# A change to a kernel

A Trainium2 kernel in raw Bass. Each change is traced through the code before it is run; then its result is given, and at the end why.

## The inputs

From the reference program:

~~~python
kernel_name = 'mk_gnn_preln_d4_gnn_r8_a297b7'
~~~

The reference program's inputs, by name, type and shape:

~~~text
x: float32 [6250, 128]
src: int32 [106250]
dst: int32 [106250]
edge_attr_128: float32 [106250, 128]
edge_attr_64: float32 [106250, 64]
L0_gnn_We: float32 [64, 128]
L0_gnn_be: float32 [128]
L0_gnn_W1: float32 [128, 128]
L0_gnn_b1: float32 [128]
L0_gnn_W2: float32 [128, 128]
L0_gnn_b2: float32 [128]
L0_gnn_gamma: float32 [128]
L0_gnn_beta: float32 [128]
L0_gnn_eps: float32 []
L1_gnn_W: float32 [128, 256]
L1_gnn_b: float32 [128]
L2_gnn_W_l: float32 [128, 128]
L2_gnn_b_l: float32 [128]
L2_gnn_W_r: float32 [128, 128]
L2_gnn_b_r: float32 [128]
L2_gnn_W_e: float32 [128, 128]
L2_gnn_att: float32 [8, 16]
L2_gnn_b_att: float32 [128]
L2_gnn_W1: float32 [128, 512]
L2_gnn_b1: float32 [512]
L2_gnn_W2: float32 [512, 128]
L2_gnn_b2: float32 [128]
L2_gnn_g1: float32 [128]
L2_gnn_be1: float32 [128]
L2_gnn_g2: float32 [128]
L2_gnn_be2: float32 [128]
L3_gnn_W1: float32 [128, 128]
L3_gnn_att_src1: float32 [4, 32]
L3_gnn_att_dst1: float32 [4, 32]
L3_gnn_b1: float32 [128]
L3_gnn_W2: float32 [128, 128]
L3_gnn_att_src2: float32 [1, 128]
L3_gnn_att_dst2: float32 [1, 128]
L3_gnn_b2: float32 [128]
~~~

## The kernel

This version passes the check below. Parts that the changes do not touch are left out, as marked.

~~~python
from collections import namedtuple
from contextlib import ExitStack
import concourse.bass as bass
import concourse.mybir as mybir
import numpy as np
F32 = mybir.dt.float32
I32 = mybir.dt.int32
ALU = mybir.AluOpType
ACT = mybir.ActivationFunctionType
AX = mybir.AxisListType.X
DVE = mybir.EngineType.DVE
SP = mybir.EngineType.SP
P = 128
D = 128
N = 6250
E = 106250
TPG = 4
GE = TPG * P
# ... lines 19 to 35 left out
AROUND = 16
# ... lines 37 to 50 left out
class At:
    def __init__(self, i, base, unroll=UNROLL):
        self.i, self.base, self.unroll = i, base, unroll
    def back(self, k):
        return At(self.i, self.base - k, self.unroll)
    def times(self, n, add=0):
        c = n * self.base + add
        return c if self.i is None else self.i * (n * self.unroll) + c
    def uses(self, slots, n=1):
        c = n * (self.base // slots + 1)
        return c if self.i is None else self.i * (n * (self.unroll // slots)) + c
    def nth(self, j=1, n=1):
        c = n * (self.base // 2) + j
        return c if self.i is None else self.i * n + c
    def slot(self, slots):
        return self.base % slots
    def exists(self):
        return self.i is not None or 0 <= self.base < G
    def batch(self):
        c = self.base // BATCH
        return c if self.i is None else self.i * (self.unroll // BATCH) + c
    def half(self):
        return self.base // BATCH % 2
    def closes(self, place):
        return self.exists() and self.base % BATCH == place
def within(nc, i, low, high):
    return nc.s_assert_within(i, low, high, skip_runtime_bounds_check_because="the loop's own bounds")
def sweep(nc, eng, first, steady, steady_end, last, emit):
    rounds = (steady_end + 1 - steady) // UNROLL
    for s in range(first, steady):
        emit(At(None, s))
    with eng.Fori(0, rounds) as i:
        i = within(nc, i, 0, rounds - 1)
        for j in range(UNROLL):
            emit(At(i, steady + j))
    for s in range(steady + rounds * UNROLL, last + 1):
        emit(At(None, s))
def sweep16(nc, eng, last, emit, first=AROUND):
    rounds = (G - first) // AROUND
    for t in range(first):
        emit(At(None, t, AROUND))
    with eng.Fori(0, rounds) as i:
        i = within(nc, i, 0, rounds - 1)
        for j in range(AROUND):
            emit(At(i, first + j, AROUND))
    for t in range(G, last + 1):
        emit(At(None, t, AROUND))
def chunk_of(t, off):
    n = t.base - off
    c = At(t.i, n // STEPS - BEHIND, AROUND // STEPS)
# ... lines 101 to 114 left out
def chunks(nc, eng, stages):
# ... lines 116 to 119 left out
    together(At(None, 0, 2))
    together(At(None, 1, 2), At(None, 2, 2))
    rounds = (CH - 3) // 2
    with eng.Fori(0, rounds) as i:
        i = within(nc, i, 0, rounds - 1)
        together(At(i, 3, 2), At(i, 4, 2))
def skewed(nc, eng, parts, stages):
    order = sorted(stages, key=lambda stage: (stage[1], -stage[0]))
# ... lines 128 to 133 left out
    for n in range(first):
        together(At(None, n, 2))
    with eng.Fori(0, rounds) as i:
        i = within(nc, i, 0, rounds - 1)
        together(At(i, first, 2))
        together(At(i, first + 1, 2))
    for n in range(first + 2 * rounds, CH + parts - 1):
        together(At(None, n, 2))
def wait_past(eng, sem, at, n, add):
    v = at.times(n, add)
    if at.i is not None or v > 0:
        eng.wait_ge(sem, v)
# ... lines 146 to 200 left out
        last = pe.transpose(out(b), source(b), ident[0:rows, 0:rows])
    return last
def piece(b):
    return slice(b * P, (b + 1) * P)
def node_phase(nc, name, ctx):
    def tile(part, shape, dt=F32):
        return ctx.enter_context(nc.sbuf_tensor(f"{name}_{part}", shape, dt))[:]
    return tile
def first_phase(nc, io, sb):
# ... lines 210 to 213 left out
    loads = [
# ... lines 215 to 219 left out
        (sb.L0_We, io.L0_We), (sb.L0_W1, io.L0_W1), (sb.L0_W2, io.L0_W2),
# ... lines 221 to 235 left out
        def tile(name, shape, dt=F32):
            return ctx.enter_context(nc.sbuf_tensor(f"setup_{name}", shape, dt))[:]
# ... lines 238 to 240 left out
        before = tile("before", [P, T], I32)
# ... lines 242 to 260 left out
        psum = sb.psum
        norm = LayerNorm(tile, "ln", s.ln, s.root)
        h = tile("h", [P, 2, TPG, D])
        bank = [psum[:, 6 + k, :] for k in range(2)]
# ... lines 265 to 406 left out
def edge_sweep(nc, io, sb, layer, narrow):
    W, WINDOWS = (NARROW, 1) if narrow else (P, TPG)
    AHEAD = 4 if narrow else 2
    H = {0: 0, 1: 1, 2: 8, 3: 4, 4: 1}[layer]
    soft = layer >= 2
    attr = {0: io.ea64T, 2: io.ea128T}.get(layer)
# ... lines 413 to 418 left out
    names = "onehot distance edge_term term_read relued scattered window_copied window_T order".split()
    if soft:
        names += ("onehotT_psum onehotT leaky logits logits_lane running lanes maxima_psum factor_log factor "
                  "factor_psum factor_copied shifted weights message").split()
    keeps = narrow and layer == 0
    s = sems(nc, phase, *names, "rel", gathered=8, attr=AHEAD, dst_rows=AHEAD, starts=AHEAD, onehot_out=8)
    rows_read = s.message if soft else s.term_read if layer == 0 else s.scattered
    with ExitStack() as ctx:
        def tile(name, shape, dt=F32):
            return ctx.enter_context(nc.sbuf_tensor(f"{phase}_{name}", shape, dt))[:]
        rel = sb.rel_group
        rows = tile("rows", [P, 8, TPG, width])
        onehot = tile("onehot", [P, 8, TPG, W])
        window = tile("window", [W, WINDOWS, D + H])
        if attr is not None:
            attrs = tile("attrs", [attr.shape[0], AHEAD, GE])
# ... lines 435 to 437 left out
        if layer == 2:
            distance = tile("distance", [P, TPG, W])
            one = tile("one", [P, 1])
            growth = tile("growth", [H, 2])
            relued = tile("relued", [P, 2, TPG, D])
        if soft:
            onehotT = tile("onehotT", [W, 2, GE])
            dst_rows = tile("dst_rows", [W, AHEAD, WINDOWS, dst_width])
            starts = tile("seg_starts", [H, AHEAD, GE + 1])
# ... lines 447 to 454 left out
        TERMS = 2 if narrow else 1
        term_bank = [sb.psum[:, k % TERMS, :] for k in range(2)]
# ... lines 457 to 465 left out
        with nc.Block() as block:
            @block.sync
            def _(sp):
                def store_onehot(g):
                    sp.wait_ge(s.onehot, g.times(1, 1))
                    sp.dma_start(io.onehots[bass.ds(g.times(1), 1)].rearrange("a p n -> (a p) n"),
                                 onehot[:, g.slot(8)].rearrange("p t w -> p (t w)")).then_inc(s.onehot_out[g.slot(8)], 16)
                def load(g):
# ... lines 474 to 476 left out
                    if layer != 1:
                        wait_past(sp, s.edge_term, g, 1, 1 - AHEAD)
                    if attr is not None:
                        sp.dma_start(attrs[:, g.slot(AHEAD), :], attr[:, bass.ds(g.times(GE), GE)]).then_inc(s.attr[g.slot(AHEAD)], 16)
                    if soft:
# ... lines 482 to 484 left out
                        for t in range(WINDOWS):
                            sp.dma_start(dst_rows[:, g.slot(AHEAD), t, :], dst_table[bass.ds(at[t], W), :]).then_inc(s.dst_rows[g.slot(AHEAD)], 16)
                        wait_past(sp, s.lanes, g, 1, 1 - AHEAD)
                        sp.dma_start(starts[:, g.slot(AHEAD), :],
                                     io.starts[0:1, bass.ds(g.times(GE), GE + 1)].rearrange("a n -> (a n)").partition_broadcast(H)).then_inc(s.starts[g.slot(AHEAD)], 16)
# ... lines 490 to 492 left out
                if keeps:
                    for g in range(G - 3, G):
                        store_onehot(At(None, g))
# ... lines 496 to 507 left out
            def _(act):
                def step(t):
                    g = t
                    if g.exists() and soft:
                        act.wait_ge(s.onehotT_psum, g.times(1, 1))
                        wait_past(act, s.edge_term, g, 1, -1)
                        act.activation(onehotT[:, g.slot(2)], onehotT_bank, ACT.Copy).then_inc(s.onehotT, 1)
                    g = t.back(3)
                    if g.exists() and soft:
                        act.wait_ge(s.shifted, g.times(1, 1))
                        wait_past(act, s.scattered, g, 1, -1)
                        act.activation(message[:, g.slot(2), :, D:D + H], shifted[:, g.slot(2)], ACT.Exp).then_inc(s.weights, 1)
                    g = t.back(4)
                    if g.exists():
                        act.wait_ge(s.scattered, g.times(1, 1))
# ... lines 523 to 525 left out
                    if g.exists() and layer == 0:
                        act.wait_ge(s.term_read, g.times(1, 1))
                        wait_past(act, s.scattered, g, 1, -1)
                        act.activation(message[:, g.slot(2)], term[:, g.slot(2)], ACT.Relu).then_inc(s.relued, 1)
# ... lines 530 to 535 left out
                    g = At(t.i, t.base + 1)
                    if g.exists() and layer == 2:
                        if g.base == 0:
                            act.wait_ge(s.order, FIRST)
                        wait_past(act, s.onehot, g, 1, 0)
                        wait_past(act, s.scattered, g, 1, -7)
# ... lines 542 to 547 left out
                        act.activation(onehot[:, g.slot(8)], distance, ACT.Relu, scale=-1.0, bias=one).then_inc(s.onehot, 1)
# ... lines 549 to 560 left out
                    if g.exists() and layer == 2:
                        act.wait_ge(s.edge_term, g.times(1, 1))
                        wait_past(act, s.term_read, g, 1, -1)
                        act.activation(relued[:, g.slot(2)].rearrange("p t n -> p (t n)"), term_bank[g.slot(2)], ACT.Relu, scale=0.8).then_inc(s.relued, 1)
# ... lines 565 to 568 left out
            def _(pe):
                def step(t):
# ... lines 571 to 578 left out
                    if g.exists() and soft:
                        pe.wait_ge(s.onehot, g.times(1, 1))
                        wait_past(pe, s.onehotT, g, 1, 0)
                        settle(pe)
                        for k in range(TPG):
                            last = pe.transpose(onehotT_bank[:, piece(k)], onehot[:, g.slot(8), k], sb.ident)
                        last.then_inc(s.onehotT_psum, 1)
                    g = t.back(4)
                    if g.exists():
                        wait_past(pe, s.window_copied, g, 1, 0)
                        pe.wait_ge(s.onehot, g.times(1, 1))
                        if soft:
                            pe.wait_ge(s.message, g.times(1, 1))
                        elif layer == 0:
                            pe.wait_ge(s.relued, g.times(1, 1))
                        else:
                            pe.wait_ge(s.gathered[g.slot(8)], g.uses(8, 16 * TPG))
                        for k in range(TPG):
                            what = rows[:, g.slot(8), k, :] if layer == 1 else message[:, g.slot(2), k, :]
                            last = pe.matmul(window_bank[:, 0 if narrow else k, :], onehot[:, g.slot(8), k], what,
                                             start=not narrow or k == 0, stop=not narrow or k == TPG - 1)
                        last.then_inc(s.scattered, 1)
                    g = t
                    if g.exists() and layer != 1:
                        wait_past(pe, s.term_read, g, 1, 1 - TERMS)
                        if attr is not None:
                            pe.wait_ge(s.attr[g.slot(AHEAD)], g.uses(AHEAD, 16))
                        if layer == 2:
                            pe.wait_ge(s.gathered[g.slot(8)], g.uses(8, 16 * TPG))
                        if soft:
                            pe.wait_ge(s.dst_rows[g.slot(AHEAD)], g.uses(AHEAD, 16 * WINDOWS))
                            pe.wait_ge(s.onehotT, g.times(1, 1))
                        for k in range(TPG):
                            out = term_bank[g.slot(2)][:, k * TERM:(k + 1) * TERM]
                            if attr is not None:
                                last = pe.matmul(out, attrs[:, g.slot(AHEAD), piece(k)], sb.L0_We if layer == 0 else sb.L2_We,
# ... lines 615 to 617 left out
                            if soft:
                                last = pe.matmul(out, onehotT[:, g.slot(2), piece(k)],
                                                 dst_rows[:, g.slot(AHEAD), 0 if narrow else k, dst_width - TERM:dst_width],
                                                 start=attr is None, stop=True)
                        last.then_inc(s.edge_term, 1)
# ... lines 623 to 647 left out
            def _(v):
# ... lines 649 to 669 left out
                def step(t):
# ... lines 671 to 691 left out
                    def onehots(g):
                        wait_past(v, s.scattered, g, 1, -7)
                        if keeps and g.base >= 8:
                            v.wait_ge(s.onehot_out[g.slot(8)], g.back(8).uses(8, 16))
                        v.tensor_tensor(onehot[:, g.slot(8)], sb.iota[:, 0:W].unsqueeze(1).broadcast_to([P, TPG, W]),
                                        rel[:, bass.ds(g.times(TPG), TPG)].unsqueeze(2).broadcast_to([P, TPG, W]), ALU.is_equal).then_inc(s.onehot, 1)
                    g = t.back(3)
                    if g.exists() and soft:
                        v.wait_ge(s.factor_psum, g.times(1, 1))
                        wait_past(v, s.weights, g, 1, -1)
                        v.tensor_tensor(shifted[:, g.slot(2)], logits[:, g.slot(2)], maxima_bank.rearrange("p (t h) -> p t h", t=TPG),
                                        ALU.subtract).then_inc(s.shifted, 1)
                    if At(t.i, t.base + 1).exists() and layer != 2:
                        onehots(At(t.i, t.base + 1))
# ... lines 706 to 709 left out
                    if g.exists() and layer == 0:
                        v.wait_ge(s.edge_term, g.times(1, 1))
                        v.wait_ge(s.gathered[g.slot(8)], g.uses(8, 16 * TPG))
                        wait_past(v, s.relued, g, 1, -1)
                        v.tensor_tensor(term[:, g.slot(2)], term_bank[g.slot(2)].rearrange("p (t n) -> p t n", t=TPG), rows[:, g.slot(8)], ALU.add).then_inc(s.term_read, 1)
                    if g.exists() and soft and layer != 2:
                        v.wait_ge(s.edge_term, g.times(1, 1))
                        v.wait_ge(s.gathered[g.slot(8)], g.uses(8, 16 * TPG))
                        wait_past(v, s.logits, g, 1, 0)
                        v.tensor_tensor(linear, term_bank[g.slot(2)][:, 0:TPG * H].rearrange("p (t h) -> p t h", t=TPG),
                                        rows[:, g.slot(8), :, D:D + H], ALU.add).then_inc(s.term_read, 1)
                    g = t.back(2)
                    if g.exists() and soft:
                        v.wait_ge(s.logits_lane, g.times(1, 1))
                        v.wait_ge(s.starts[g.slot(AHEAD)], g.uses(AHEAD, 16))
                        wait_past(v, s.factor_log, g, 1, 0)
                        before = running[:, 1 - g.slot(2), GE - 1:GE]
                        v.tensor_tensor_scan(running[:, g.slot(2)], starts[:, g.slot(AHEAD), 0:GE], lane_bank[0:H], before,
                                             ALU.add, ALU.max).then_inc(s.running, 1)
                    g = t.back(1)
                    if g.exists() and layer == 2:
                        v.wait_ge(s.relued, g.times(1, 1))
                        wait_past(v, s.logits, g, 1, -1)
                        v.scalar_tensor_tensor(term[:, g.slot(2)], term_bank[g.slot(2)].rearrange("p (t n) -> p t n", t=TPG), 0.2, relued[:, g.slot(2)],
                                               ALU.mult, ALU.add).then_inc(s.term_read, 1)
                    if g.exists() and soft and layer != 2:
                        v.wait_ge(s.term_read, g.times(1, 1))
# ... lines 737 to 739 left out
                    if g.exists() and soft:
                        v.wait_ge(s.running, g.times(1, 1))
                        wait_past(v, s.maxima_psum, g, 1, -1)
                        v.tensor_tensor_scan(maxima[:, g.slot(2), ::-1], starts[:, g.slot(AHEAD), GE:0:-1], running[:, g.slot(2), ::-1],
                                             NEG, ALU.add, ALU.max).then_inc(s.lanes, 1)
                    g = t.back(3)
                    if g.exists() and soft:
                        v.wait_ge(s.weights, g.times(1, 1))
                        wait_past(v, s.scattered, g, 1, -1)
# ... lines 749 to 752 left out
                    if g.exists() and soft and layer != 2:
                        v.wait_ge(s.lanes, g.times(1, 1))
                        wait_past(v, s.factor, g, 1, -1)
                        v.tensor_scalar(factor_log[:, g.slot(2):g.slot(2) + 1], running[:, 1 - g.slot(2), GE - 1:GE], maxima[:, g.slot(2), 0:1], 0.0,
                                        ALU.subtract, ALU.min).then_inc(s.factor_log, 1)
                    g = t.back(1)
                    if g.exists() and layer == 2:
                        v.wait_ge(s.term_read, g.times(1, 1))
                        v.tensor_tensor(term[:, g.slot(2)], term[:, g.slot(2)], sb.L2_att.unsqueeze(1).broadcast_to([P, TPG, D]), ALU.mult).then_inc(s.leaky, 1)
                    if g.exists() and layer == 2:
                        v.wait_ge(s.leaky, g.times(1, 1))
                        wait_past(v, s.shifted, g, 1, -1)
                        v.tensor_reduce(logits[:, g.slot(2)], term[:, g.slot(2)].rearrange("p t (h c) -> p t h c", h=H), AX, ALU.add).then_inc(s.logits, 1)
                if not narrow:
                    v.wait_ge(s.rel, 16)
                sweep(nc, v, -1, 7, G - 2, G + 4, step)
    phase_end(nc, s)
class MlpNodes:
    def __init__(self, nc, io, sb, tile, banks):
        self.io, self.sb = io, sb
        self.up_bank, self.down_bank = banks
        self.s = sems(nc, "nodes0", "scale", "mean_var", "var", "root", "rstd", "bn_scale", "bn_shift", in_=2, up=2, mid=2, down=2, out=2, stats=2)
        self.one_eps = tile("one_eps", [P, 1])
        self.h_in = tile("h_in", [P, 2, CN])
        self.mid = tile("mid", [P, 2, CN])
        self.stat = tile("stat", [P, NCH, 6])
        self.mean_var = tile("mean_var", [P, 2])
        self.std = tile("std", [P, 1])
    def combine(self, v, c):
        k, s = c.slot(2), self.s
        freed(v, s.up, c)
        v.scalar_tensor_tensor(self.h_in[:, k], self.sb.hT[:, chunk_nodes(c)], self.one_eps, self.sb.sums[:, chunk_nodes(c)],
                               ALU.mult, ALU.add).then_inc(s.in_[k], 1)
    def up(self, pe, c, t):
        k, s = c.slot(2), self.s
        pe.wait_ge(s.in_[k], c.nth())
        passed(pe, s.mid, c)
        settle(pe)
        pe.matmul(self.up_bank[:, 0:CN], self.sb.L0_W1, self.h_in[:, k], start=True, stop=True).then_inc(s.up[k], 1)
    def relu(self, act, c, t):
        k, s = c.slot(2), self.s
        act.wait_ge(s.up[k], c.nth())
        freed(act, s.down, c)
        act.activation(self.mid[:, k], self.up_bank[:, 0:CN], ACT.Relu, bias=self.sb.L0_b1).then_inc(s.mid[k], 1)
    def down(self, pe, c, t):
        k, s = c.slot(2), self.s
        pe.wait_ge(s.mid[k], c.nth())
        passed(pe, s.out, c)
        settle(pe)
        pe.matmul(self.down_bank[:, 0:CN], self.sb.L0_W2, self.mid[:, k], start=True, stop=True).then_inc(s.down[k], 1)
    def out(self, act, c, t):
        k, s = c.slot(2), self.s
        act.wait_ge(s.down[k], c.nth())
        act.wait_ge(s.in_[k], c.nth())
        settle(act)
        act.activation(self.sb.sums[:, chunk_nodes(c)], self.down_bank[:, 0:CN], ACT.Identity, bias=self.sb.L0_b2).then_inc(s.out[k], 1)
    def statistics(self, v, c, t):
        k, s = c.slot(2), self.s
        v.wait_ge(s.out[k], c.nth())
        passed(v, s.out, c)
        settle(v)
        v.bn_stats(self.stat[:, bass.ds(c.times(1), 1), :].rearrange("p c s -> p (c s)"), self.sb.sums[:, bass.ds(c.times(SN), SN)]).then_inc(s.stats[k], 1)
    def batch_norm(self, v):
        s, sb = self.s, self.sb
        v.wait_ge(s.stats[0], NCH - NCH // 2)
        v.wait_ge(s.stats[1], NCH // 2)
        v.bn_aggr(self.mean_var, self.stat.rearrange("p c s -> p (c s)")).then_inc(s.mean_var, 1)
        v.wait_ge(s.mean_var, 1)
        v.tensor_scalar(self.std, self.mean_var[:, 1:2], LN_EPS, None, ALU.add).then_inc(s.var, 1)
        v.wait_ge(s.root, 1)
        v.reciprocal(self.std, self.std).then_inc(s.rstd, 1)
        v.wait_ge(s.rstd, 1)
        v.tensor_tensor(sb.bn_scale, self.std, sb.L0_gamma, ALU.mult).then_inc(s.bn_scale, 1)
        v.wait_ge(s.bn_scale, 1)
        v.tensor_tensor(sb.bn_shift, sb.bn_scale, self.mean_var[:, 0:1], ALU.mult).then_inc(s.bn_shift, 1)
        v.wait_ge(s.bn_shift, 1)
        v.tensor_tensor(sb.bn_shift, sb.L0_beta, sb.bn_shift, ALU.subtract).then_inc(s.bn_shift, 1)
    def take_root(self, act):
        act.wait_ge(self.s.var, 1)
        act.activation(self.std, self.std, ACT.Sqrt).then_inc(self.s.root, 1)
# ... lines 833 to 839 stand in the diff
        def tile(name, shape, dt=F32):
# ... lines 841 to 847 stand in the diff
        nodes = MlpNodes(nc, io, sb, tile, [sb.psum[:, k, :] for k in (2, 3)])
        with nc.Block() as block:
            @block.sync
            def _(sp):
# ... lines 852 to 858 stand in the diff
                                 onehot[:, g.slot(8)].rearrange("p t w -> p (t w)")).then_inc(s.onehot_out[g.slot(8)], 16)
                def step(t):
                    if t.back(3).exists():
# ... lines 862 to 867 stand in the diff
            @block.gpsimd
            def _(pool):
                for g in range(G):
                    k = g % AROUND
                    if g >= AROUND:
                        pool.wait_ge(s.term_read, g + 1 - AROUND)
                    for t in range(TPG):
                        pool.indirect_dma_start(rows[:, k, t, :], None, io.table0[0:NCH * CN],
                                                bass.IndirectOffsetOnAxis(sb.sources[:, g * TPG + t:g * TPG + t + 1], 0)).then_inc(s.gathered[k], 16)
            @block.scalar
            def _(act):
                def step(t):
                    g = t.back(1)
                    if g.exists():
                        act.wait_ge(s.term_read, g.times(1, 1))
                        act.activation(term[:, g.slot(4)], term[:, g.slot(4)], ACT.Relu).then_inc(s.relued, 1)
                    node_steps(act, t, (2, nodes.relu), (4, nodes.out))
                sweep16(nc, act, LAST, step, 4 * AROUND)
# ... lines 886 to 897 stand in the diff
                    pe.wait_ge(s.relued, g.times(1, 1))
                    wait_past(pe, s.order, g, 1, -1)
                    settle(pe)
                    for b in range(TPG):
# ... lines 902 to 908 stand in the diff
                    node_steps(pe, t, (1, nodes.up), (3, nodes.down))
                sweep16(nc, pe, LAST, step, 4 * AROUND)
            @block.vector
            def _(v):
                v.tensor_scalar(nodes.one_eps, sb.L0_eps, 1.0, None, ALU.add).then_inc(nodes.s.scale, 1)
                v.memset(sb.sums, 0.0).then_inc(s.cleared, 1)
                v.wait_ge(s.cleared, 1)
                v.wait_ge(nodes.s.scale, 1)
                loaded = {}
                def column(t, g):
                    if t.i is None:
                        _, at = nc.values_load_multi_w_load_instructions(sb.window_row[0:1, bass.ds(g.times(TPG), 1)], engines=[DVE], min_val=0, max_val=N,
                                                                         skip_runtime_bounds_check_because=BOUND)
                        return at[0]
                    if t.base % BATCH == 0:
                        row = sb.window_row[0:1, bass.ds(g.times(TPG), BATCH * TPG)].rearrange("a (g t) -> a g t", t=TPG)[:, :, 0]
                        _, at = nc.values_load_multi_w_load_instructions(row, engines=[DVE], min_val=0, max_val=N,
                                                                         skip_runtime_bounds_check_because=BOUND)
                        for k in range(BATCH):
                            loaded[t.base + k] = at[k]
                    return loaded[t.base]
                def onehots(g):
                    if g.back(8).exists():
                        v.wait_ge(s.scattered, g.back(8).times(1, 1))
                        v.wait_ge(s.onehot_out[g.slot(8)], g.back(8).uses(8, 16))
                    v.tensor_tensor(onehot[:, g.slot(8)], sb.iota[:, 0:W].unsqueeze(1).broadcast_to([P, TPG, W]),
                                    sb.rel_group[:, bass.ds(g.times(TPG), TPG)].unsqueeze(2).broadcast_to([P, TPG, W]), ALU.is_equal).then_inc(s.onehot, 1)
                def add_rows(g):
                    v.wait_ge(s.edge_term, g.times(1, 1))
                    v.wait_ge(s.gathered[g.slot(AROUND)], g.uses(AROUND, 16 * TPG))
                    wait_past(v, s.scattered, g, 1, -3)
                    v.tensor_tensor(term[:, g.slot(4)], term_bank[g.slot(4)].rearrange("p (t n) -> p t n", t=TPG), rows[:, g.slot(AROUND)], ALU.add).then_inc(s.term_read, 1)
                def add(t, g):
                    columns = sb.sums[:, bass.ds(column(t, g), W)]
                    v.wait_ge(s.scattered, g.times(1, 1))
                    wait_past(v, s.order, g, 1, 0)
                    v.tensor_tensor(columns, columns, window[g.slot(2)], ALU.add).then_inc(s.order, 1)
                def combine(v, c, t):
                    g = t.back(STEPS + 1)
                    if t.i is None and g.base >= G:
                        g = At(None, G - 1, AROUND)
                    v.wait_ge(s.order, g.times(1, 1))
                    nodes.combine(v, c)
                def step(t):
                    if t.exists():
                        onehots(t)
                        add_rows(t)
                    if t.back(4).exists():
                        add(t, t.back(4))
                    node_steps(v, t, (0, combine), (5, nodes.statistics))
                sweep16(nc, v, LAST, step, 4 * AROUND)
                nodes.batch_norm(v)
    phase_end(nc, tuple(s) + tuple(nodes.s))
class MeanNodes:
    def __init__(self, nc, io, sb, tile, banks):
        self.io, self.sb = io, sb
        self.own_bank, self.sum_bank, self.flip_bank, self.proj_bank = banks
        self.s = sems(nc, "nodes1", staged=2, products=2, degree=2, alone=2, inverse=2, mean=2, own=2, summed=2, x_new=2,
                      stats=2, mean_var=2, var=2, root=2, rstd=2, shift=2, h=2, flipped=2, kept=2, copied=2, proj=2, rows=2, stored=2)
        self.h_in = tile("h_in", [P, 2, CN])
        self.sum_in = tile("sum_in", [P, 2, CN])
        self.degree_in = tile("degree_in", [1, 2, CN])
        self.degree = tile("degree", [P, 2, CB])
        self.alone = tile("alone", [P, 2, CB])
        self.inverse = tile("inverse", [P, 2, CB])
        self.mean = tile("mean", [P, 2, CB, D])
        self.stat = tile("stat", [P, 2, CB, 6])
        self.mean_var = tile("mean_var", [P, 2, CB, 2])
        self.std = tile("std", [P, 2, CB])
        self.rstd = tile("rstd", [P, 2, CB])
        self.shift = tile("shift", [P, 2, CB])
        self.h = tile("h", [P, 2, CB, D])
        self.h_out = tile("h_out", [P, 2, CN])
        self.rows = tile("node_rows", [P, 2, CB, 2 * D])
        self.bias_own = self.own_bank[:, 0:CN].rearrange("p (b f) -> p b f", b=CB)
        self.own_sum = self.own_bank[:, CN:2 * CN].rearrange("p (b f) -> p b f", b=CB)
        self.sums = self.sum_bank[:, 0:CN].rearrange("p (b f) -> p b f", b=CB)
        self.degrees = self.sum_bank[:, CN:CN + CB]
        self.proj = self.proj_bank.rearrange("p (b f) -> p b f", b=CB)
    def stage(self, act, c):
# ... lines 989 to 995 left out
        k, s, sb = c.slot(2), self.s, self.sb
# ... lines 997 to 1102 left out
        k, s, io = c.slot(2), self.s, self.io
# ... lines 1104 to 1109 left out
def sum_sweep(nc, io, sb):
    W = NARROW
    phase = "sum1"
    names = "cleared flipped flat scattered order replicated".split()
    s = sems(nc, phase, *names, gathered=AROUND, onehot=AROUND, onehotT_out=4)
    LAST = STEPS * (NCH - 1 + BEHIND) + 14
    with ExitStack() as ctx:
        def tile(name, shape, dt=F32):
            return ctx.enter_context(nc.sbuf_tensor(f"{phase}_{name}", shape, dt))[:]
        rows = tile("rows", [P, AROUND, TPG, D + 1])
        onehot = tile("onehot", [P, AROUND, TPG, W])
# ... lines 1121 to 1127 left out
        with nc.Block() as block:
            @block.sync
            def _(sp):
                def load_onehot(g):
                    k = g.slot(AROUND)
                    if g.back(AROUND).exists():
                        sp.wait_ge(s.scattered, g.back(AROUND).times(1, 1))
                    sp.dma_start(onehot[:, k].rearrange("p t w -> p (t w)"),
                                 io.onehots[bass.ds(g.times(1), 1)].rearrange("a p n -> (a p) n")).then_inc(s.onehot[k], 16)
# ... lines 1137 to 1156 left out
            def _(pool):
                for g in range(G):
                    k = g % AROUND
                    if g >= AROUND:
                        pool.wait_ge(s.scattered, g + 1 - AROUND)
# ... lines 1162 to 1165 left out
            def _(act):
                def stage(act, c, t):
                    g = t.back(LAG + 2)
                    if t.i is None and g.base >= G:
                        g = At(None, G - 1, AROUND)
                    act.wait_ge(s.order, g.times(ORDER, ORDER))
                    nodes.stage(act, c)
                def step(t):
                    if t.exists():
# ... lines 1175 to 1177 left out
                        if t.back(AROUND).exists():
                            act.wait_ge(s.scattered, t.back(AROUND).times(1, 1))
# ... lines 1180 to 1184 left out
            def _(pe):
                def flip_onehot(g):
                    pe.wait_ge(s.onehot[g.slot(AROUND)], g.uses(AROUND, 16))
                    wait_past(pe, s.flat, g, 1, -1)
                    settle(pe)
                    for b in range(TPG):
                        last = pe.transpose(flip_bank[g.slot(2)][:, piece(b)], onehot[:, g.slot(AROUND), b], sb.ident)
                    last.then_inc(s.flipped, 1)
                def scatter(g):
# ... lines 1194 to 1198 left out
                    for b in range(TPG):
                        pe.matmul(window[q], rows[:, g.slot(AROUND), b, 0:D], onehot[:, k, b], start=b == 0, stop=b == TPG - 1)
                    pe.matmul(degrees[q], counts[:, k:k + 1], sb.ident[0:W, 0:W], start=True, stop=True).then_inc(s.scattered, 1)
# ... lines 1202 to 1209 left out
            def _(v):
                v.memset(sb.sums, 0.0).then_inc(s.cleared, 1)
                v.memset(sb.weight_sums[0:1], 0.0).then_inc(s.cleared, 1)
                v.wait_ge(s.cleared, 2)
# ... lines 1214 to 1226 left out
                def add(t, g):
                    at, q = column(t, g), g.slot(2)
                    v.wait_ge(s.scattered, g.times(1, 1))
# ... lines 1230 to 1242 left out
        self.io, self.sb, self.last = io, sb, layer == 4
# ... lines 1244 to 1331 left out
        k, s, io = c.slot(2), self.s, self.io
# ... lines 1333 to 1357 left out
def soft_sweep(nc, io, sb, layer):
    H = {2: 8, 3: 4, 4: 1}[layer]
    L, W = H * BATCH, NARROW
# ... lines 1361 to 1365 left out
    AHEAD = 4
    DST = AHEAD if full else BATCH
# ... lines 1368 to 1370 left out
    names = ("order cleared starts_in cont_in rows_T rows_out edge_term z leaky src_out logits lanes_out running backward fend carry_psum carry shift init_psum init maxima "
             "shifted factor_log weights_lane factor spread weights_T weights_out factor_psum factor_out columns message "
             "scattered window_copied window_T").split()
    s = sems(nc, phase, *names, gathered=AROUND, attr=AHEAD, dst_rows=DST, onehotT=4, onehot=4)
    with ExitStack() as ctx:
        def tile(name, shape, dt=F32):
            return ctx.enter_context(nc.sbuf_tensor(f"{phase}_{name}", shape, dt))[:]
        rows = tile("rows", [P, AROUND, TPG, width])
        onehot = tile("onehot", [P, 4, TPG, W])
# ... lines 1380 to 1384 left out
        weights = tile("weights", [P, 2, TPG, L])
# ... lines 1386 to 1394 left out
        if full:
            attrs = tile("attrs", [P, AHEAD, GE])
            dst_rows = tile("dst_rows", [2 * W, AHEAD, D])
# ... lines 1398 to 1403 left out
        term_bank = sb.psum[:, 0, :]
# ... lines 1405 to 1417 left out
        def added(act, t):
            g = t.back(LAG + 2)
            if t.i is None and g.base >= G:
                g = At(None, G - 1, AROUND)
            act.wait_ge(s.order, g.times(ORDER, ORDER))
        def side(g):
            return slice(g.slot(2) * W, g.slot(2) * W + W)
        def pair(g):
            return g.slot(8) // 2
        with nc.Block() as block:
            @block.sync
            def _(sp):
                def load_first(g):
                    k = g.slot(AHEAD)
                    wait_past(sp, s.edge_term, g, 1, 1 - AHEAD)
                    if full:
                        sp.dma_start(attrs[:, k], io.ea128T[:, bass.ds(g.times(GE), GE)]).then_inc(s.attr[k], 16)
# ... lines 1435 to 1439 left out
                    if full:
                        sp.dma_start(dst_rows[side(g), k], dst_table[bass.ds(at[0], W), :]).then_inc(s.dst_rows[k], 16)
                    else:
                        if g.base == 0 and g.i is None:
                            sp.wait_ge(s.cleared, CLEARED)
                        j = g.slot(BATCH)
                        sp.dma_start(dst_cols[side(g), j // 2, j::BATCH], dst_table[bass.ds(at[0], W), dst_width - H:dst_width],
                                     allow_slow_non_contiguous=True).then_inc(s.dst_rows[j], 16)
                def load_starts(g):
                    if g.back(BATCH).exists():
                        sp.wait_ge(s.backward, g.back(BATCH).uses(BATCH))
                    else:
                        sp.wait_ge(s.cleared, CLEARED)
# ... lines 1453 to 1457 left out
                def load_onehot(g):
                    k = g.slot(4)
                    wait_past(sp, s.scattered, g, 1, -3)
                    sp.dma_start(onehot[:, k].rearrange("p t w -> p (t w)"),
                                 io.onehots[bass.ds(g.times(1), 1)].rearrange("a p n -> (a p) n")).then_inc(s.onehot[k], 16)
# ... lines 1463 to 1486 left out
            def _(act):
                def take_sources(g):
                    for j in range(BATCH):
                        x = At(g.i, g.base + j, AROUND)
# ... lines 1491 to 1497 left out
                def step(t):
# ... lines 1499 to 1501 left out
                    if g.closes(0):
                        q = g.half()
                        act.wait_ge(s.weights_T, g.uses(BATCH))
                        if not full and g.back(2 * BATCH).exists():
                            act.wait_ge(s.scattered, g.back(BATCH).times(1))
                        act.activation(weights[:, q].rearrange("p t l -> p (t l)"), weights_bank, ACT.Copy).then_inc(s.weights_out, 1)
                    g = t.back(LAG)
                    if g.exists() and full:
                        act.wait_ge(s.weights_out, g.uses(BATCH))
                        wait_past(act, s.scattered, g, 1, -1)
                        j = g.slot(BATCH)
                        act.activation(message[:, g.slot(2), :, D:D + H], weights[:, g.half(), :, j::BATCH], ACT.Copy).then_inc(s.columns, 1)
# ... lines 1514 to 1519 left out
                    if g.exists() and full:
                        act.wait_ge(s.scattered, g.times(1, 1))
# ... lines 1522 to 1545 left out
            def _(pe):
                def edge_terms(g):
                    k = g.slot(AHEAD)
                    pe.wait_ge(s.gathered[g.slot(AROUND)], g.uses(AROUND, 16 * TPG))
                    wait_past(pe, s.rows_out, g, 1, 0)
                    settle(pe)
                    for b in range(TPG):
                        last = pe.transpose(rows_bank[:, piece(b)], rows[:, g.slot(AROUND), b, :], sb.ident)
                    last.then_inc(s.rows_T, 1)
                    wait_past(pe, s.z, g, 1, 0)
                    pe.wait_ge(s.attr[k], g.uses(AHEAD, 16))
                    pe.wait_ge(s.dst_rows[k], g.uses(AHEAD, 16))
                    pe.wait_ge(s.onehotT[pair(g)], g.uses(8, 16))
                    pe.matmul(term_bank, sb.L2_We, attrs[:, k], start=True, stop=False)
                    pe.matmul(term_bank, dst_rows[side(g), k], onehotT[side(g), pair(g)], start=False, stop=True).then_inc(s.edge_term, 1)
# ... lines 1561 to 1566 left out
                def dst_logits(g):
# ... lines 1568 to 1575 left out
                    pe.matmul(lane_bank[g.half()], dst_cols[:, j // 2], onehotT[:, pair(g)], start=j == 1, stop=False).then_inc(s.edge_term, 2)
# ... lines 1577 to 1582 left out
                def scatter(g):
                    k = g.slot(4)
                    wait_past(pe, s.window_copied, g, 1, 0)
                    pe.wait_ge(s.onehot[k], g.uses(4, 16))
                    pe.wait_ge(s.columns, g.times(1, 1))
                    pe.wait_ge(s.message, g.times(1, 1))
                    for b in range(TPG):
                        last = pe.matmul(window_bank, onehot[:, k, b], message[:, g.slot(2), b, :], start=b == 0, stop=b == TPG - 1)
                    last.then_inc(s.scattered, 1)
                def scatter_T(g):
# ... lines 1593 to 1595 left out
                    pe.wait_ge(s.onehot[k], g.uses(4, 16))
                    pe.wait_ge(s.weights_out, g.uses(BATCH))
                    settle(pe)
                    for b in range(TPG):
                        pe.matmul(bank[0:H, P:P + W], weights[:, q, b, j::BATCH], onehot[:, k, b], start=b == 0, stop=b == TPG - 1)
                    pe.wait_ge(s.message, g.times(1, 1))
                    settle(pe)
                    for b in range(TPG):
                        last = pe.matmul(bank[:, 0:W], message[:, g.slot(4), b, :], onehot[:, k, b], start=b == 0, stop=b == TPG - 1)
                    last.then_inc(s.scattered, 1)
# ... lines 1606 to 1611 left out
                def step(t):
                    if t.exists():
                        (edge_terms if full else dst_logits)(t)
# ... lines 1615 to 1653 left out
            def _(v):
                v.memset(sb.sums, 0.0).then_inc(s.cleared, 1)
                v.memset(sb.weight_sums[0:H], 0.0).then_inc(s.cleared, 1)
                v.memset(starts[:, GE:GE + 1], 0.0).then_inc(s.cleared, 1)
                v.memset(carry[:, 0:1], 0.0).then_inc(s.cleared, 1)
                if not full:
                    v.memset(dst_cols, 0.0).then_inc(s.cleared, 1)
                v.wait_ge(s.cleared, CLEARED)
# ... lines 1662 to 1674 left out
                def add(t, g):
# ... lines 1676 to 1683 left out
                    v.wait_ge(s.window_T if full else s.scattered, g.times(1, 1))
# ... lines 1685 to 1729 left out
                def weigh(g):
                    j = g.slot(BATCH)
                    v.wait_ge(s.weights_out, g.uses(BATCH))
                    wait_past(v, s.scattered, g, 1, -1 if full else -3)
# ... lines 1734 to 1737 left out
                def step(t):
# ... lines 1739 to 1757 left out
                    if g.exists() and full:
                        v.wait_ge(s.edge_term, g.times(1, 1))
                        v.wait_ge(s.rows_out, g.times(1, 1))
                        v.tensor_tensor(z[:, g.slot(2)], term_bank, z[:, g.slot(2)], ALU.add).then_inc(s.z, 1)
# ... lines 1762 to 1835 left out
def norm1_phase(nc, io, sb, name="norm1"):
# ... lines 1837 to 2029 left out
def ffn_phase(nc, io, sb, name="ffn"):
# ... lines 2031 to 2331 left out
def build(nc, io):
    def dram(name, shape):
        return nc.dram_tensor(name, shape, F32, kind="Internal").ap()
    io = named(
        **io,
        starts=dram("segment_starts", (1, EP + 1)), cont=dram("segment_goes_on", (1, EP)),
        rel_tile=dram("rel_tile", (P, T)), lane_starts=dram("lane_starts", (G // BATCH, 8 * BATCH, GE)), lane_cont=dram("lane_cont", (G // BATCH, 8 * BATCH, GE)),
        onehots=dram("onehots", (G, P, TPG * NARROW)), onehotsT=dram("onehotsT", (G, NARROW, GE)),
        table0=dram("table0", (NP, D)), table1=dram("table1", (NP, D + 1)),
# ... lines 2341 to 2344 left out
    with ExitStack() as ctx:
        def tile(name, shape, dt=F32):
            return ctx.enter_context(nc.sbuf_tensor(name, shape, dt))[:]
        sb = named(
# ... lines 2349 to 2357 left out
            L0_We=tile("L0_We", [64, D]), L0_W1=tile("L0_W1", [P, D]), L0_W2=tile("L0_W2", [P, D]),
# ... lines 2359 to 2369 left out
            psum=ctx.enter_context(nc.psum_tensor("psum", [P, 8, GE], F32))[:],
# ... lines 2371 to 2377 left out
def laid_out(a):
# ... lines 2379 to 2386 left out
    row = lambda x: np.asarray(x).reshape(-1)
# ... lines 2388 to 2390 left out
    return {
# ... lines 2392 to 2403 left out
        "ea64T": pad_rows(np.asarray(a["edge_attr_64"]), EP).T,
# ... lines 2405 to 2409 left out
        "L0_We": a["L0_gnn_We"], "L0_W1": a["L0_gnn_W1"], "L0_W2": a["L0_gnn_W2"],
# ... lines 2411 to 2426 left out
    arrays, io = {}, {}
# ... lines 2428 to 2430 left out
        io[name] = nc.dram_tensor(f"in_{name}", value.shape, mybir.dt.from_np(value.dtype), kind="ExternalInput").ap()
# ... lines 2432 to 2435 left out
~~~

## The check

Each version is built for the chip and then run in the instruction-level simulator with its race detector on. The run must end, and the outputs must be finite and agree with the reference within bounds. A version can fail by a data race, a semaphore race, a deadlock, NaN or inf, wrong values, a read of memory that it has not written, or a refusal by the build. The simulator fills memory that was never written with NaN and refuses most reads of bytes that still belong to an earlier tile.

## Change 1, to the kernel above

~~~diff
--- before.py
+++ after.py
@@ -833,7 +833,7 @@
 def term_sweep(nc, io, sb):
     W, AHEAD = NARROW, 8
     phase = "term0"
-    names = "cleared onehot edge_term term_read relued scattered order".split()
+    names = "cleared onehot edge_term term_read relued scattered order weights".split()
     s = sems(nc, phase, *names, gathered=AROUND, attr=AHEAD, onehot_out=8)
     LAST = STEPS * (NCH - 1 + BEHIND) + 8
     with ExitStack() as ctx:
@@ -841,7 +841,11 @@
             return ctx.enter_context(nc.sbuf_tensor(f"{phase}_{name}", shape, dt))[:]
         rows = tile("rows", [P, AROUND, TPG, D])
         onehot = tile("onehot", [P, 8, TPG, W])
-        attrs = tile("attrs", [64, AHEAD, GE])
+        attrs = tile("attrs", [P, AHEAD // 2, GE])
+        We = tile("We", [P, D])
+        sides = (slice(0, 64), slice(64, P))
+        def attrs_of(g):
+            return attrs[sides[g.slot(2)], g.slot(AHEAD) // 2]
         term = tile("term", [P, 4, TPG, D])
         term_bank = [sb.psum[:, k, :] for k in (0, 1, 6, 7)]
         window = [sb.psum[:, 4 + k, 0:W] for k in range(2)]
@@ -852,7 +856,7 @@
                 def load_attrs(g):
                     k = g.slot(AHEAD)
                     wait_past(sp, s.edge_term, g, 1, 1 - AHEAD)
-                    sp.dma_start(attrs[:, k, :], io.ea64T[:, bass.ds(g.times(GE), GE)]).then_inc(s.attr[k], 16)
+                    sp.dma_start(attrs_of(g), io.ea64T[:, bass.ds(g.times(GE), GE)]).then_inc(s.attr[k], 16)
                 def store_onehot(g):
                     sp.wait_ge(s.onehot, g.times(1, 1))
                     sp.dma_start(io.onehots[bass.ds(g.times(1), 1)].rearrange("a p n -> (a p) n"),
@@ -862,6 +866,8 @@
                         store_onehot(t.back(3))
                     if t.exists():
                         load_attrs(t)
+                for side in sides:
+                    sp.dma_start(We[side], io.L0_We).then_inc(s.weights, 16)
                 sweep16(nc, sp, G + 3, step, AROUND)
                 for k in range(8):
                     sp.wait_ge(s.onehot_out[k], 16 * (G // 8))
@@ -886,12 +892,17 @@
                 nodes.take_root(act)
             @block.tensor
             def _(pe):
-                def edge_terms(g):
-                    wait_past(pe, s.term_read, g, 1, -3)
-                    pe.wait_ge(s.attr[g.slot(AHEAD)], g.uses(AHEAD, 16))
+                pe.wait_ge(s.weights, 32)
+                def edge_terms(even):
+                    odd = At(even.i, even.base + 1, even.unroll)
+                    wait_past(pe, s.term_read, odd, 1, -3)
+                    pe.wait_ge(s.attr[even.slot(AHEAD)], even.uses(AHEAD, 16))
+                    pe.wait_ge(s.attr[odd.slot(AHEAD)], odd.uses(AHEAD, 16))
                     for b in range(TPG):
-                        last = pe.matmul(term_bank[g.slot(4)][:, piece(b)], attrs[:, g.slot(AHEAD), piece(b)], sb.L0_We, start=True, stop=True)
-                    last.then_inc(s.edge_term, 1)
+                        for g, side in zip((even, odd), sides):
+                            term_of = pe.matmul(term_bank[g.slot(4)][:, piece(b)], attrs_of(g)[:, piece(b)], We[side], start=True, stop=True)
+                            if b == TPG - 1:
+                                term_of.then_inc(s.edge_term, 1)
                 def scatter(g):
                     q = g.slot(2)
                     pe.wait_ge(s.onehot, g.times(1, 1))
@@ -902,7 +913,7 @@
                         last = pe.matmul(window[q], term[:, g.slot(4), b, :], onehot[:, g.slot(8), b], start=b == 0, stop=b == TPG - 1)
                     last.then_inc(s.scattered, 1)
                 def step(t):
-                    if t.exists():
+                    if t.exists() and t.slot(2) == 0:
                         edge_terms(t)
                     if t.back(3).exists():
                         scatter(t.back(3))
~~~

### Trace

1. Hunks in order.
- Hunk 1: adds the semaphore `weights` to `term_sweep`.
- Hunk 2: `attrs` goes from [64, 8, 512] to [128, 4, 512]; new SBUF tile `We` [128, 128]; `sides`; `attrs_of(g)` picks the partition half by `g.slot(2)` and the column slot by `g.slot(8) // 2`.
- Hunk 3: `load_attrs` writes `attrs_of(g)`, same `s.attr[k]`, same wait on `s.edge_term`.
- Hunk 4: two sync DMAs copy `io.L0_We` into `We[0:64]` and `We[64:128]`, each +16 on `s.weights`.
- Hunk 5: PE waits `s.weights >= 32`; `edge_terms` handles a pair, interleaving matmuls into `term_bank[even.slot(4)]` and `term_bank[odd.slot(4)]`; two increments of `s.edge_term`; the `term_read` wait is now counted from `odd`.
- Hunk 6: `edge_terms` runs on even steps only.

2. Counts. E = 106250 and GE = 512 give 207.5, so 208 groups cover the edges. The definition of G is left out; 208 = 13 × 16 fits `rounds = (G - first) // AROUND` and `16 * (G // 8)`. With G even, the last pair is (206, 207), so `odd` exists. Inside the loop PE bases are 64..79 with unroll 16, so `slot(2)`, `slot(4)` and `slot(8)` computed from `base` hold on every trip, and `odd` keeps `even.unroll`.

3. `attrs` slots. g=0: partitions 0:64, slot 0; g=1: 64:128, slot 0; g=6: 0:64, slot 3; g=7: 64:128, slot 3; g=8: as g=0. Each region recurs every 8 groups, one to one with `s.attr[k]`. Does a load overwrite a region still read? `wait_past(sp, s.edge_term, g, 1, 1 - AHEAD)` needs `edge_term >= g-7`. For g=8 that is 1, the increment on the even matmul at b=3 of pair (0,1), the last reader of region g=0. For g=9 it is 2, the odd matmul at b=3, last reader of region g=1. The Trainium skill, TensorE: Matmul & The Clock Gate, states that matmuls start and end in program order, also across row tiles, so count n means groups 0..n-1 are done. For g=207: 200, groups 0..199. The overwrite is ordered.

4. Reads of `attrs`. Pair (100, 101) waits `attr[4] >= 16 × 13 = 208` and `attr[5] >= 208`; group 100 is the 13th use of slot 4. A slot's next DMA waits on the consumer as in step 3, so one DMA per semaphore is in flight. Source `io.ea64T[:, ...]` is [64, 512], the destination [64, 512].

5. `We`. Both halves are written by the DMAs of hunk 4, [64, 128] each as `L0_We=tile("L0_We", [64, D])` implies. Two DMAs share `s.weights`, but the only wait is at 32, the full total, which both must supply. It precedes every PE instruction of the block. `We` is a fresh tile and both halves are written before the first read.

6. Operand legality. Even: `lhsT` attrs[0:64] × 128 columns, `rhs` We[0:64], output [128, 128]. Odd: both operands start at partition 64, one of 0/32/64/96, and match each other; output starts at PSUM partition 0. These are two row tiles. The Trainium skill, PSUM — Partial Sum Buffer, warns that different row tiles may not write one bank at once. Within a pair the banks are (0, 1) or (6, 7). Bank 0 and 6 only ever take row tile 0, banks 1 and 7 only row tile 64, also across pairs. Scatter uses banks 4, 5 and the node matmuls 2, 3. Every matmul of `edge_terms` has `start=True, stop=True` on its own 128 columns, so cleared bits lose no partial sum.

7. Reuse of `term_bank`. `wait_past(pe, s.term_read, odd, 1, -3)` needs `term_read >= odd-3`, meaning `add_rows` is done for groups 0..odd-4. Pair (4,5) waits 2 and rewrites banks 0, 1, read by groups 0 and 1. Pair (2,3) has value 0 and first use of banks 6, 7. Pair (206,207) waits 204, covering 202 and 203. Both banks are free at the write.

8. Reads of `term_bank`. `add_rows(g)` waits `edge_term >= g+1`. For even g=4 that is the even b=3 matmul, last writer of bank 0; the odd b=3 matmul may still write bank 1, another bank. For g=5 the count 6 closes bank 1. Final count: 104 pairs × 2 = 208 = G.

9. Can the earlier demand for `attr[odd]` close a cycle? PE order: E(0,1), E(2,3), S(0), E(4,5), S(1), S(2), E(6,7), S(3)..., where step t holds E(t,t+1) then S(t-3). E(t,t+1) needs `load_attrs(t+1)` at sync step t+1, preceded by `store_onehot(t-2)`, which waits `onehot >= t-1`. On DVE, `onehots(t-2)` follows `add_rows(t-3)` (needs E of t-3, in pair t-4 or earlier) and `add(t-3, t-7)` (needs S(t-7), PE step t-4). `onehots(t-2)` itself waits S(t-10) and an older store. All lie before step t on PE. The load's own wait is `edge_term >= t-6`, met by pair t-8 and the even half of nothing later: count after pair (t-8, t-7) is t-6. E also needs `term_read >= t-2`, `add_rows(t-3)`, same chain. For t=10: store 8, `onehots(8)`, `add_rows(7)`, S(3), all earlier.

10. Scatter. S(t-3) waits `relued >= t-2`, from `add_rows(t-3)`, whose E came earlier, and `order >= t-4`, `add` of group t-5 at DVE step t-1. That follows `add_rows(t-1)`, which needs E of group t-1. For t odd, t-1 is even, issued at step t-1; for t even, t-1 was issued at step t-2. `add_rows(t-1)` waits `scattered >= t-4`, S(t-5), step t-2. With t=5: S(2) needs add(0) at DVE step 4, after `add_rows(4)`, after E(4,5) at PE step 4. The chain runs backwards in PE order.

11. Node steps. `node_steps` is left out. The only new coupling is that PE step t needs DVE up to `onehots(t-2)`, so DVE steps up to t-3 entire. S(t-3) in the same PE step of the old code already needs `add` at DVE step t-1, but after E; S(t-4) at step t-1 needed DVE step t-2's `add`, which comes after `onehots(t-2)`. So that DVE point is already passed when E(t,t+1) is reached, and the node work adds no new edge.

12. Neighbours. `edge_terms` had no `settle(pe)` before and after. Neighbours on PE are full-row scatter and node matmuls to other banks. `sb.L0_We` stays loaded for `edge_sweep`. Space per partition: `attrs` falls from 16384 to 8192 bytes, `We` adds 512. The pool wait on `term_read` keeps its meaning. `weights` is in `tuple(s)` for `phase_end`. One more semaphore is taken; the kernel-wide total cannot be formed from the printed lines.

13. Weighing. No certain fault came out of the steps. The riskiest new access is the odd matmul writing `term_bank[odd.slot(4)]` from row tile 64 one step early, closed by `wait_past(pe, s.term_read, odd, 1, -3)` and by the separate banks of step 6. Next is the shared `s.weights`, closed by the wait at 32. The version is expected to pass.

Verdict before the run: it passes the check (chance of passing: 85 in 100).

### Result

The version passed the check. It also gave the right result on a Trainium2 chip.

## Why change 1 passed

A near version failed with a data race:

~~~text
PsumBankConflict: PSUM bank conflict (core 0): PE WRITE(psum) and the earlier PE WRITE(psum) both use PSUM bank 0, partitions 0-31, and nothing orders them: the earlier instruction is PE instruction #56 and engine PE is only synchronized with PE instructions through #55. PSUM collision: two Tensor Engine matmuls from different row tiles (stationary operands at SBUF partitions 0 and 64, tiling mode 64x128) write the same PSUM bank quadrant (partitions 0-127 and 0-127) without ordering. The PE array runs different row tiles of one tiling mode concurrently; on trn2 this is NRT error 1004 (PSUM_COLLISION) at 4 or more fp32 columns per matmul and silently wrong sums at 1-2 columns.
[cut]
~~~

From that version to this one (the hunks that bear on the fault; one other is left out):

~~~diff
--- before.py
+++ after.py
@@ -842,7 +842,9 @@
         rows = tile("rows", [P, AROUND, TPG, D])
         onehot = tile("onehot", [P, 8, TPG, W])
-        attrs = tile("attrs", [P, AHEAD, GE // 2])
+        attrs = tile("attrs", [P, AHEAD // 2, GE])
         We = tile("We", [P, D])
-        halves = (slice(0, 64), slice(64, P))
+        sides = (slice(0, 64), slice(64, P))
+        def attrs_of(g):
+            return attrs[sides[g.slot(2)], g.slot(AHEAD) // 2]
         term = tile("term", [P, 4, TPG, D])
         term_bank = [sb.psum[:, k, :] for k in (0, 1, 6, 7)]
@@ -855,6 +857,5 @@
                     k = g.slot(AHEAD)
                     wait_past(sp, s.edge_term, g, 1, 1 - AHEAD)
-                    for h in range(2):
-                        sp.dma_start(attrs[halves[h], k, :], io.ea64T[:, bass.ds(g.times(GE, h * (GE // 2)), GE // 2)]).then_inc(s.attr[k], 16)
+                    sp.dma_start(attrs_of(g), io.ea64T[:, bass.ds(g.times(GE), GE)]).then_inc(s.attr[k], 16)
                 def store_onehot(g):
                     sp.wait_ge(s.onehot, g.times(1, 1))
@@ -892,11 +893,15 @@
             @block.tensor
             def _(pe):
-                def edge_terms(g):
-                    wait_past(pe, s.term_read, g, 1, -3)
-                    pe.wait_ge(s.attr[g.slot(AHEAD)], g.uses(AHEAD, 32))
-                    for b in range(TPG // 2):
-                        for h in range(2):
-                            last = pe.matmul(term_bank[g.slot(4)][:, piece(2 * h + b)], attrs[halves[h], g.slot(AHEAD), piece(b)], We[halves[h]], start=True, stop=True)
-                    last.then_inc(s.edge_term, 1)
+                pe.wait_ge(s.weights, 32)
+                def edge_terms(even):
+                    odd = At(even.i, even.base + 1, even.unroll)
+                    wait_past(pe, s.term_read, odd, 1, -3)
+                    pe.wait_ge(s.attr[even.slot(AHEAD)], even.uses(AHEAD, 16))
+                    pe.wait_ge(s.attr[odd.slot(AHEAD)], odd.uses(AHEAD, 16))
+                    for b in range(TPG):
+                        for g, side in zip((even, odd), sides):
+                            term_of = pe.matmul(term_bank[g.slot(4)][:, piece(b)], attrs_of(g)[:, piece(b)], We[side], start=True, stop=True)
+                            if b == TPG - 1:
+                                term_of.then_inc(s.edge_term, 1)
                 def scatter(g):
                     q = g.slot(2)
@@ -908,7 +913,6 @@
                         last = pe.matmul(window[q], term[:, g.slot(4), b, :], onehot[:, g.slot(8), b], start=b == 0, stop=b == TPG - 1)
                     last.then_inc(s.scattered, 1)
-                pe.wait_ge(s.weights, 32)
                 def step(t):
-                    if t.exists():
+                    if t.exists() and t.slot(2) == 0:
                         edge_terms(t)
                     if t.back(3).exists():
~~~

The most fragile place is the matmul loop of `edge_terms`, where two row tiles (stationary operands at partitions 0 and 64) issue back to back with no wait. The deciding rule is in the Trainium skill, PSUM — Partial Sum Buffer, and the message agrees: different row tiles must not write one bank at the same time.

The line that keeps it right is `pe.matmul(term_bank[g.slot(4)][:, piece(b)], attrs_of(g)[:, piece(b)], We[side], ...)` under `zip((even, odd), sides)`. With `term_bank` on banks (0, 1, 6, 7), even groups use partitions 0:64 and banks 0 or 6, odd groups use 64:128 and banks 1 or 7. Each bank gets a single row tile.

The near version split one group over both halves: `term_bank[g.slot(4)][:, piece(2 * h + b)]` with `We[halves[h]]`. For g=0, b=0, h=0 writes columns 0:128 of bank 0 and h=1 writes columns 256:384 of the same bank, with nothing between them. The message reports a pair of this form: bank 0, partitions 0 and 64, mode 64x128. Disjoint columns do not help; the message gives error 1004 from 4 fp32 columns, and these have 128. The kernel before the change used `sb.L0_We` and a 64-partition `attrs`, one row tile.

Bank reuse one step early is closed by `wait_past(pe, s.term_read, odd, 1, -3)`.

The trace in hindsight. Step 6 decided it: the row-tile warning, tested against banks (0, 1) and (6, 7). Step 2 rested on left-out lines for G = 208 and for G being even. Step 5 took the shape of `io.L0_We` from the `sb` tile. Step 11 rested on the left-out `node_steps`, and step 12 on the left-out `phase_end` and `settle`. The pass settles the semaphore total, the legality of operands at partition 64 and the absence of a wait cycle. The right result on the chip agrees with the bank assignment.

To carry over. When a change moves K=64 matmul operands onto both partition halves, list the PSUM bank each row tile writes and check that unordered matmuls from partitions 0 and 64 never share a bank and quadrant, even at disjoint columns.
